# A change to a kernel

A Trainium2 kernel in raw Bass. Each change is traced through the code before it is run; then its result is given, and at the end why.

## The inputs

From the reference program:

~~~python
kernel_name = 'mk_decoder_preln_d1_seqx_r2_2d5325'
~~~

The reference program's inputs, by name, type and shape:

~~~text
x: float32 [4, 2048, 512]
ctx_1024: float32 [4, 128, 512]
mask_BxS2_bf1: bool [4, 128]
L0_attn_qkv_w: float32 [1536, 512]
L0_attn_qkv_b: float32 [1536]
L0_attn_out_w: float32 [512, 512]
L0_attn_out_b: float32 [512]
L0_xattn_Wq: float32 [512, 512]
L0_xattn_bq: float32 [512]
L0_xattn_Wk: float32 [512, 512]
L0_xattn_bk: float32 [512]
L0_xattn_Wv: float32 [512, 512]
L0_xattn_bv: float32 [512]
L0_xattn_Wo: float32 [512, 512]
L0_xattn_bo: float32 [512]
L0_ffn_Win: float32 [512, 64]
L0_ffn_bin_: float32 [64]
L0_ffn_W1: float32 [64, 16]
L0_ffn_b1: float32 [64, 16]
L0_ffn_W2: float32 [64, 16]
L0_ffn_b2: float32 [64]
L0_ffn_Wout: float32 [64, 512]
L0_ffn_bout: float32 [512]
~~~

## The kernel

This version passes the check below. Parts that the changes do not touch are left out, as marked.

~~~python
from contextlib import ExitStack
import numpy as np
import concourse.bass as bass
from concourse import mybir
F32 = mybir.dt.float32
F32R = mybir.dt.float32r
F16 = mybir.dt.float16
U8 = mybir.dt.uint8
ALU = mybir.AluOpType
ACT = mybir.ActivationFunctionType
AX = mybir.AxisListType
P = 128
D = 512
DK = D // P
R = 4
S = 2048
H = 16
DH = D // H
C = 128
TILES = S // P
SCALE = DH ** -0.5
EPS = 1e-5
# ... lines 23 to 30 left out
def wait(eng, sem, count):
    if isinstance(count, int) and count <= 0:
        return
    eng.wait_ge(sem, count)
def wait_each(eng, *pairs):
    pairs = [(sem, count if isinstance(count, int) else eng.snap(count)) for sem, count in pairs]
    for sem, count in pairs:
# ... lines 38 to 40 left out
def run_steps(eng, step, last):
    for j in (-1, 0, 1, 2):
        step(j, j % 2)
    with eng.Fori(0, (TILES - 4) // 2) as i:
        step(2 * i + 3, 1)
        step(2 * i + 4, 0)
    for j in range(TILES - 1, last + 1):
        step(j, j % 2)
def run_self_steps(eng, step):
    for j in (-1, 0, 1, 2):
        step(j, j % 2)
# ... lines 52 to 58 stand in the diff
def has(j, shift=0):
# ... lines 60 to 66 stand in the diff
        def sem(name):
            return stack.enter_context(nc.semaphore(name))
        ident, wqkv, bout = keep["ident"], keep["wqkv"], keep["bout"]
        with ExitStack() as early:
            def sb0(name, shape, dt=F32):
                return early.enter_context(nc.sbuf_tensor(name, shape, dt))
            wk = [sb0(f"wk{h}", [P, DK, D], F32R) for h in range(2)]
            ctxT = [sb0(f"ctxT{h}", [P, DK, R * C], F32R) for h in range(2)]
            ctx = sb0("ctx", [P, R, D])
            vT = sb0("vT", [P, DK, R * C])
            with ExitStack() as later:
# ... lines 78 to 80 left out
            raw2 = sb0("raw2", [P, DK, D])
            mask = sb0("mask", [P, R * C])
            maskfill = sb0("maskfill", [P, R * C], F32R)
            raw1 = sb0("raw1", [P, DK, D])
# ... lines 85 to 87 left out
        xres = [sb(f"xres{p}", [P, R, D]) for p in range(2)]
# ... lines 89 to 92 left out
        x = [keep["x_tile"], sb("x_tile1", [P, R, D])]
        prod_pool = sb("prod_pool", [P, 2, D])
        wout = [None, sb("wout1", [P, DK, D], F32R)]
# ... lines 96 to 102 stand in the diff
        w_first = sb("w_first", [P, 3, D])
        wv = xT[1]
        khi = ctxT[1]
# ... lines 106 to 109 left out
        stats = sb("stats", [P, R, 6])
        mv = sb("mv", [P, R, 2])
        vare = sb("vare", [P, R])
        rstd = sb("rstd", [P, R])
        nmr = sb("nmr", [P, R])
        half = sb("half", [P, R])
# ... lines 116 to 118 left out
        x_in_sem = [keep["x_in"], sem("x_in1")]
        x1_out = [sem(f"x1_out{p}") for p in range(2)]
        consts, fill_set = sem("consts"), sem("fill_set")
        bn_done, mv_done, var_done, rstd_done, nmr_done, xn_done = (
            sem("bn_done"), sem("mv_done"), sem("var_done"), sem("rstd_done"), sem("nmr_done"), sem("xn_done"))
        res_done = sem("res_done")
# ... lines 125 to 132 left out
        out_psum, x1_done = sem("out_psum"), sem("x1_done")
# ... lines 134 to 141 left out
        mask_f, mask_inv, fill_ready, mask_rows = sem("mask_f"), sem("mask_inv"), sem("fill_ready"), sem("mask_rows")
        k_out, v_out, m_out = sem("k_out"), sem("v_out"), sem("m_out")
        shift_ready, w_fixed, xn_raw = sem("shift_ready"), sem("w_fixed"), sem("xn_raw")
        vscale = keep["vscale"]
        k_dram, v_dram = scratch["k"], scratch["v"]
        def chunk(c):
            cols = slice(c * D, (c + 1) * D)
            return w_in["wqkv"][:, cols], wqkv[0][:, :, cols], wqkv[1][:, :, cols]
        first = [(w_in["wv"], wv[0][:, :, :], wv[1][:, :, :]), (w_in["wk"], wk[0][:, :, :], wk[1][:, :, :]),
                 chunk(0), chunk(1), chunk(2), (w_in["wout"], wout[0][:, :, :], wout[1][:, :, :])]
# ... lines 152 to 157 stand in the diff
        blocks = "(k p) n -> p k n"
        stage_win, stage_wf = xn[:, :, 0:2 * M], xn[:, :, 2 * M:2 * M + P]
        pieces = [([(qk[:, 0, :, :], w_in["wq"].rearrange(blocks, p=P))], keep["wq"], qk[:, 0, :, :]),
                  ([(qk[:, 1, :, :], w_in["wo"].rearrange(blocks, p=P))], keep["wo"], qk[:, 1, :, :]),
                  ([(stage_win[:, :, M * z:M * z + M], w_in["win"].rearrange(blocks, p=P)) for z in range(2)],
                   keep["win"], stage_win),
                  ([(stage_wf[M * z:M * z + M, :, :], w_in["wf"].rearrange("m (k n) -> m k n", k=DK))
                    for z in range(2)], keep["wf"], stage_wf)]
        def wait_x(eng, j, p, shift):
            q = (p + shift) % 2
            count = 16 * ((j + shift) // 2 + 1) if isinstance(j, int) else 8 * (j + shift - q) + 16
# ... lines 169 to 171 left out
        def _(sp):
            def rows(j):
                return bass.ds(j * P, P) if isinstance(j, int) else bass.ds(sp.snap(j * P), P)
            def load_piece(n):
                wait(sp, p_lo, FREED[n])
                sp.dma_start(raw[SLOT[n]][:, :, :],
                             first[n][0].rearrange("(k p) n -> p k n", p=P)).then_inc(in_raw[SLOT[n]], 16)
            def store_ctx():
                sp.wait_ge(mask_rows, 1)
                sp.dma_start(scratch["mask"].rearrange("r p c -> p r c"),
                             maskfill[:, :].rearrange("p (r c) -> p r c", c=C).bitcast(F32)).then_inc(m_out, 16)
                sp.wait_ge(k_lo, DK)
                for r in range(R):
                    cols = slice(r * C, (r + 1) * C)
                    sp.dma_start(k_dram[r, :, 0, :, :], khi[:, :, cols].bitcast(F32)).then_inc(k_out, 16)
                    sp.dma_start(k_dram[r, :, 1, :, :], klo[:, :, cols].bitcast(F32)).then_inc(k_out, 16)
                sp.wait_ge(v_l, R)
                for r in range(R):
                    for a in range(2):
                        sp.dma_start(v_dram[r, :, a, :], vparts[:, r, a, :]).then_inc(v_out, 16)
            sp.dma_start(ctx[:, :, :], ctx_in.rearrange("b c d -> c b d")).then_inc(in_ctx, 16)
            load_piece(0)
            sp.dma_start(x[0][:, :, :], x_in[:, 0:P, :].rearrange("t p d -> p t d")).then_inc(x_in_sem[0], 16)
# ... lines 195 to 198 left out
            def step(j, p):
                if is_step(j, -1):
                    sp.wait_ge(p_lo, 3)
# ... lines 202 to 204 left out
                if has(j, 2):
                    at = rows(j + 2)
                    wait_each(sp, (xn_done, R * (j + 1)), (res_done, j + 1))
                    sp.dma_start(x[p][:, :, :],
                                 x_in[:, at, :].rearrange("t p d -> p t d")).then_inc(x_in_sem[p], 16)
                if is_step(j, TILES):
                    sp.wait_ge(qk_sum, R * TILES)
                    sp.wait_ge(xt_psum, R * TILES)
                    for n, (loads, _, _) in enumerate(pieces):
                        for dst, part in loads:
                            sp.dma_start(dst, part).then_inc(in_w[n], 16)
# ... lines 216 to 231 stand in the diff
                base = 8 * a + 4 * (t - 2)
                wait(pool, prob_done, a + 1)
                wait(pool, qkv_sb, N_QKV * (a + 1))
                wait(pool, at_psum, R * (a - 1) + t + 1)
                for s in (0, 2):
# ... lines 237 to 244 left out
                    nc.gpsimd.tensor_tensor(dst, prod_pool[:, 0, :], prod_pool[:, 1, :],
                                            ALU.add).then_inc(pool_step, 1)
                pool.wait_ge(pool_step, base + 4)
                nc.gpsimd.tensor_tensor(attn[:, t, :], attn[:, t, :], prod_pool[:, 0, :],
                                        ALU.add).then_inc(attn_pool, 1)
                pool.wait_ge(attn_pool, 2 * a + t - 1)
            def step(j, p):
                if has(j, 1):
                    wait(pool, var_done, j + 2)
                    wait(pool, xn_done, R * (j + 1))
                    nc.gpsimd.tensor_tensor(rstd[:, :], vare[:, :], half[:, :], ALU.pow).then_inc(rstd_done, 1)
# ... lines 256 to 261 left out
                    pool.wait_ge(m_out, 16)
                    pool.wait_ge(k_out, 16 * 2 * R)
# ... lines 264 to 270 stand in the diff
                        wait(pool, x1_out[p], 8 * (j - p))
                    wait_x(pool, j, p, 0)
                    for t in range(R):
                        last = nc.gpsimd.tensor_tensor(xres[p][:, t, :], x[p][:, t, :], bout[:, :], ALU.add)
                    last.then_inc(res_done, 1)
            def shift_weights(c):
# ... lines 277 to 279 left out
                nc.gpsimd.tensor_tensor(raw[SLOT[n]][:, :, :], raw[SLOT[n]][:, :, :],
                                        shift[:, c:c + 1, :].to_broadcast([P, DK, D]), ALU.add).then_inc(w_fixed, 1)
# ... lines 282 to 285 left out
            nc.gpsimd.memset(half[:, :], -0.5).then_inc(consts, 1)
# ... lines 287 to 289 left out
        def _(pe):
# ... lines 291 to 314 left out
            def step(j, p):
                def turn_free(n):
                    kind, t = TB_TURNS[n - 2] if n >= 2 else TB_TURNS[n + 6]
                    at = j if n >= 2 else j - 1
                    if kind == "a":
                        wait(pe, at_lo, R * (at - 1) + t + 1) if has(at, -1) else None
                    else:
                        wait(pe, xt_lo, R * (at + 1) + t + 1) if has(at, 1) and not is_step(at, -2) else None
# ... lines 323 to 333 left out
                def xn_T(t):
                    if not has(j, 1):
                        return
                    wait(pe, xn_done, R * (j + 1) + t + 1)
# ... lines 338 to 341 left out
                    transpose_row(n % 2, xn, t).then_inc(xt_psum, 1)
# ... lines 343 to 423 left out
        def _(act):
            def step(j, p):
                def a_hi(t):
# ... lines 427 to 431 left out
                    nc.scalar.activation(aT[t % 2][0][:, :, :].rearrange("p k n -> p (k n)"),
                                         tb[TB_TURNS.index(("a", t)) % 2][:, :], ACT.Copy).then_inc(at_hi, 1)
                def x_hi(t):
# ... lines 435 to 441 left out
                    nc.scalar.activation(xT[1 - p][0][:, :, tok], bank, ACT.Copy).then_inc(xt_hi, 1)
                def take(g):
# ... lines 444 to 453 left out
                    nc.scalar.activation(dst, qb[g % 4][:, :], ACT.Copy,
                                         scale=SCALE if c == 0 else 1.0).then_inc(qkv_sb, 1)
                def first_hi(n):
# ... lines 457 to 459 left out
                    nc.scalar.activation(first[n][1], raw[SLOT[n]][:, :, :], ACT.Copy).then_inc(p_hi, 1)
                def split_hi(n):
# ... lines 462 to 465 left out
                    act.wait_ge(qkv_psum, N_QKV * TILES)
                    for k in range(DK):
                        if n == 1:
                            last = nc.scalar.activation(whi[:, k, :], staging[:, k, :], ACT.Copy,
                                                        scale=keep["vscale"][:, k:k + 1])
                        elif k == 0:
                            last = nc.scalar.activation(whi, staging, ACT.Copy)
                    last.then_inc(w_hi, 1)
                if is_step(j, -1):
                    for k in range(DK):
                        act.wait_ge(trans, k + 1)
# ... lines 477 to 483 stand in the diff
                    wait(act, rstd_done, j + 2)
                    wait_x(act, j, p, 1)
                    wait(act, xt_psum, R * (j + 1))
                    for t in range(R):
                        last = nc.scalar.activation(xn[:, t, :], x[1 - p][:, t, :], ACT.Identity, bias=nmr[:, t:t + 1],
                                                    scale=rstd[:, t:t + 1])
                    last.then_inc(xn_raw, 1)
# ... lines 491 to 497 stand in the diff
                        if m == 2:
                            first_hi(2)
                        act.wait_ge(v_prod, m + 1)
                        nc.scalar.activation(vT[:, m, :], qb[m][:, :], ACT.Identity, bias=bkv[:, 1, m:m + 1]
                                             ).then_inc(v_sb, 1)
                if is_step(j, 0):
                    for m in range(DK):
                        act.wait_ge(k_masked, m + 1)
                        nc.scalar.activation(khi[:, m, :], kT[:, m, :], ACT.Copy).then_inc(k_hi, 1)
                split_hi(0)
                split_hi(1)
# ... lines 509 to 514 stand in the diff
                        act.wait_ge(v_trans, r + 1)
                        nc.scalar.activation(vparts[:, r, 0, :], (tb + ob)[r][:, :], ACT.Copy).then_inc(v_h, 1)
                if is_step(j, 0):
# ... lines 518 to 531 left out
            for i, name in enumerate(("bk", "bv")):
                act.dma_start(bkv[:, i, :], b_in[name]).then_inc(in_bkv, 16)
            act.dma_start(shift[:, :, :].rearrange("p c n -> p (c n)"),
                          b_in["bqkv"].rearrange("(o n) -> o n", o=1).to_broadcast([P, 3 * D])).then_inc(in_bias, 16)
            act.dma_start(w_first[:, :, :].rearrange("p c n -> p (c n)"),
                          w_in["wqkv"][0:1, :].to_broadcast([P, 3 * D])).then_inc(in_bias, 16)
# ... lines 538 to 541 left out
        def _(dve):
            def step(j, p):
                a = j - 1
                def score_mul(t):
# ... lines 546 to 551 left out
                    nc.vector.tensor_tensor(prod[:, 0:n, :], qk[:, 1, 0:n, :],
                                            qk[:, 0, t:t + 1, :].to_broadcast([P, n, D]), ALU.mult).then_inc(qk_mul, 1)
                def score_sum(t):
# ... lines 555 to 558 left out
                    nc.vector.tensor_reduce(logit[:, t, 0:n, :].rearrange("p s h -> p (s h)"),
                                            prod[:, 0:n, :].rearrange("p s (h d) -> p (s h) d", d=DH),
                                            AX.X, ALU.add).then_inc(qk_sum, 1)
                def stats_of(n, ahead):
# ... lines 563 to 565 left out
                    last.then_inc(bn_done, 1)
                    wait(dve, bn_done, n + 1)
                def variance_of(n):
                    for t in range(R):
                        last = nc.vector.bn_aggr(mv[:, t, :], stats[:, t, :])
                    last.then_inc(mv_done, 1)
                    wait(dve, mv_done, n + 1)
                    wait(dve, rstd_done, n)
                    nc.vector.tensor_scalar(vare[:, :], mv[:, :, 1], EPS, None, ALU.add).then_inc(var_done, 1)
                def shift_mean():
                    if not has(j, 1):
                        return
                    wait(dve, rstd_done, j + 2)
                    wait(dve, xn_done, R * (j + 1))
# ... lines 580 to 751 left out
            def keys():
                dve.wait_ge(in_bkv, 32)
                for m in range(DK):
                    dve.wait_ge(k_prod, m + 1)
                    nc.vector.scalar_tensor_tensor(out=kT[:, m, :], in0=qb[m][:, :], scalar=bkv[:, 0, m:m + 1], in1=mask[:, :],
                                                   op0=ALU.add, op1=ALU.mult).then_inc(k_masked, 1)
            def keys_lo():
                for m in range(DK):
                    dve.wait_ge(k_hi, m + 1)
                    nc.vector.tensor_tensor(klo[:, m, :], kT[:, m, :], khi[:, m, :].bitcast(F32),
                                            ALU.subtract).then_inc(k_lo, 1)
            def values():
                for r in range(R):
                    dve.wait_ge(v_h, r + 1)
                    nc.vector.tensor_tensor(vparts[:, r, 1, :], (tb + ob)[r][:, :], vparts[:, r, 0, :], ALU.subtract).then_inc(v_l, 1)
# ... lines 767 to 790 left out
TURNS = [turn for t in range(R) for turn in slot_turns(t)]
# ... lines 792 to 803 left out
def active(j, kind, i):
    shift = {"pv": -(i == 0), "aT": -(i == 0), "wo": -(i < 2), "x2T": -(i < 3), "pT": 0,
             "xT": 1, "q": 1, "s": -1, "out": -2}[kind]
    return has(j, shift)
# ... lines 808 to 813 left out
def bank_before(j, turn):
    at = TURNS.index(turn) - 4
    while True:
        step, place = (j, at) if at >= 0 else (j - 1, at + len(TURNS))
        if isinstance(step, int) and step < -1:
            return None
        kind, i = TURNS[place]
        if active(step, kind, i):
            return kind, TURNS_OVER[kind](step, i)
# ... lines 823 to 829 stand in the diff
        def sem(name):
            return stack.enter_context(nc.semaphore(name))
        ident, vscale = keep["ident"], keep["vscale"]
        wq, wo, win, wf = keep["wq"], keep["wo"], keep["win"], keep["wf"]
# ... lines 834 to 838 left out
        b2 = sb("b2", [P, 1])
        ones = sb("ones", [P, P], F32R)
# ... lines 841 to 847 stand in the diff
        xT = [sb(f"xT_c{h}", [P, DK, 4 * P], F32R) for h in range(2)]
        q = [sb(f"q{h}", [P, DK, 4 * P], F32R) for h in range(2)]
# ... lines 850 to 854 left out
        x2T = [sb(f"x2T{h}", [P, DK, 4 * P], F32R) for h in range(2)]
# ... lines 856 to 858 left out
        gT = [sb(f"gT{h}", [P, 4 * P], F32R) for h in range(2)]
        ntop = sb("ntop", [P, H])
# ... lines 861 to 868 stand in the diff
        ring = [stack.enter_context(nc.psum_tensor(f"ring{i}", [P, 512], F32)) for i in range(4)]
        psum = {k: sem(f"psum_{k}") for k in TURNS_OVER}
        taken = {k: sem(f"taken_{k}") for k in TURNS_OVER}
        hi = {k: sem(f"hi_{k}") for k in ("xT", "x2T", "aT", "pT", "q")}
        in_small = sem("in_small")
# ... lines 874 to 881 stand in the diff
        relu_done, hinged, g_hi, g_lo = sem("relu_done"), sem("hinged"), sem("g_hi"), sem("g_lo")
        stored = [[sem(f"stored{p}_{t}") for t in range(R)] for p in range(2)]
        small = [(bo[:, :], b_in["bo"].rearrange("(o n) -> o n", o=1).to_broadcast([P, D])),
                 (bf[:, :], b_in["bf"].rearrange("(o n) -> o n", o=1).to_broadcast([P, D])),
                 (bq[:, :], b_in["bq"]), (bin_[0:M, :], b_in["bin"]), (bin_[M:2 * M, :], b_in["bin"]),
                 (b2[0:M, :], b_in["b2"])]
        small += [(hinge[M * z:M * z + M, n, :], b_in[name][z]) for n, name in enumerate(("w1", "b1", "w2"))
                  for z in range(2)]
        block = stack.enter_context(nc.Block())
        @block.sync
        def _(sp):
            def load_ctx(j, p):
                row = j // 4
                rows = [row * P]
                rows = rows if isinstance(j, int) else [sp.snap(first) for first in rows]
                wait_each(sp, (scored, 16 * j), (psum["pv"], 4 * (j - 1)))
                sp.dma_start(kt[:, :, :, :].bitcast(F32), k_flat[bass.ds(rows[0], P), :, :, :]).then_inc(k_in, 16)
                sp.dma_start(fill[:, :].bitcast(F32), mask_flat[bass.ds(rows[0], P), :]).then_inc(k_in, 16)
                sp.dma_start(v[:, p, :, :], v_flat[bass.ds(rows[0], P), :, :]).then_inc(v_in[p], 16)
            k_flat = scratch["k"].rearrange("r p a m c -> (r p) a m c")
# ... lines 902 to 907 stand in the diff
                return bass.ds(first, count)
            def store(j, p, t):
                at = tokens((j - 2) * (R * P) + t * P, P)
                wait(sp, taken["out"], TURNS_OVER["out"](j, t))
                sp.dma_start(out_flat[at, :], x2[p][:, t, :]).then_inc(stored[p][t], 16)
            def step(j, p):
                if has(j, 1) and not is_step(j, -1):
# ... lines 915 to 920 stand in the diff
                    if active(j, "out", t):
                        store(j, p, t)
                if has(j, 1):
                    load_ctx(j + 1, 1 - p)
            run_steps(sp, step, TILES + 1)
            store(TILES + 1, 1, 3)
            for p in range(2):
                for t in range(R):
                    sp.wait_ge(stored[p][t], 16 * (TILES // 2))
        @block.gpsimd
        def _(pool):
            def step(j, p):
# ... lines 933 to 942 stand in the diff
                        pool.wait_ge(in_small, 16 * len(small))
                    wait(pool, taken["wo"], 4 * (j - 1) + i + 1)
                    nc.gpsimd.tensor_tensor(xr[1 - p][:, i, :], x1[:, i, :], bo[:, :], ALU.add).then_inc(res_done, 1)
                for t in range(R):
                    if active(j, "x2T", t):
                        over = TURNS_OVER["x2T"](j, t)
                        pp, tt = tile_at(t, 3, p)
                        wait(pool, var2_done, over)
                        nc.gpsimd.tensor_tensor(rstd2[:, :], vare2[:, :], half[:, 0:1], ALU.pow).then_inc(rstd2_done, 1)
                        wait(pool, psum["x2T"], over - 1)
                        nc.gpsimd.tensor_tensor(xn2[:, :], x2[pp][:, tt, :], mv2[:, 0:1].to_broadcast([P, D]),
                                                ALU.subtract).then_inc(x2m_done, 1)
                        wait(pool, x2m_done, over)
                        wait(pool, rstd2_done, over)
                        nc.gpsimd.tensor_tensor(xn2[:, :], xn2[:, :], rstd2[:, 0:1].to_broadcast([P, D]),
                                                ALU.mult).then_inc(xn2_done, 1)
                        nc.gpsimd.tensor_tensor(x2[pp][:, tt, :], x2[pp][:, tt, :], bf[:, :],
# ... lines 960 to 971 stand in the diff
                            residual(0)
                        if t == 2:
# ... lines 974 to 976 left out
            nc.gpsimd.memset(half[:, :], -0.5)
            nc.gpsimd.memset(ones[:, :].bitcast(F32), 1.0).then_inc(k_zero, 1)
            pool.wait_ge(k_zero, 1)
            run_steps(pool, step, TILES + 1)
        @block.tensor
        def _(pe):
# ... lines 983 to 996 left out
            def step(j, p):
                for t in range(R):
                    cols = slice(t * P, (t + 1) * P)
                    if has(j):
# ... lines 1001 to 1004 left out
                        for i in range(4):
                            part = slice(DH * i, DH * (i + 1))
# ... lines 1007 to 1009 left out
                        for n, (a, b) in enumerate(PASSES):
                            for m in range(DK):
                                for i in range(4):
                                    part = slice(DH * i, DH * (i + 1))
# ... lines 1014 to 1040 left out
                    if t in (1, 2) and has(j, 1):
                        for i in (2 * t - 2, 2 * t - 1):
                            wait(pe, xn_done, 4 * (j + 1) + i + 1)
                            transpose_tile(bank(j, p, ("xT", i)), xn[:, i % 2, :]).then_inc(psum["xT"], 1)
# ... lines 1045 to 1049 left out
                    if t == 3 and active(j, "s", 0):
                        wait(pe, taken["x2T"], 4 * j)
                        for i in range(2):
                            dst = bank(j, p, ("s", i))
                            part = slice(2 * P * i, 2 * P * (i + 1))
# ... lines 1055 to 1059 left out
                        transpose_tile(bank(j, p, ("x2T", t)), xn2).then_inc(psum["x2T"], 1)
# ... lines 1061 to 1081 left out
        def _(act):
# ... lines 1083 to 1085 left out
            def step(j, p):
                def hinges(first, count):
# ... lines 1088 to 1090 left out
                    for i in range(first, first + count):
                        wait(act, hinged, PAIRS * (j - 1) + i - 3)
                        nc.scalar.activation(relu[:, i % 4, :], s_sb[:, :], ACT.Relu, bias=hinge[:, 1, i:i + 1],
                                             scale=hinge[:, 0, i:i + 1]).then_inc(relu_done, 1)
                for t in range(R):
                    for g in range(4):
# ... lines 1097 to 1101 left out
                        if has(j):
# ... lines 1103 to 1106 left out
                            for h in range(4 * g, 4 * g + 4):
                                last = nc.scalar.activation(prob[:, h, :], sc[g][:, (h % 4) * C:(h % 4 + 1) * C],
                                                            ACT.Exp, bias=ntop[:, h:h + 1],
                                                            accum_out=total[:, t % 2, head_of(h):head_of(h) + 1])
# ... lines 1111 to 1132 left out
                    if t == 3 and active(j, "s", 0):
                        wait(act, hinged, PAIRS * j)
                        wait(act, psum["out"], 4 * (j - 1))
                        nc.scalar.activation(gT[0][:, :], g_sb[:, :], ACT.Copy).then_inc(g_hi, 1)
# ... lines 1137 to 1140 left out
        def _(dve):
            def take_lo(j, p, kind, i, dst, hi_part):
                wait(dve, hi[kind], TURNS_OVER[kind](j, i))
                src = ring[bank_of(p, (kind, i))][:, :]
                nc.vector.tensor_tensor(dst, src, hi_part, ALU.subtract).then_inc(taken[kind], 1)
            def step(j, p):
                def hinges(first, count):
# ... lines 1148 to 1150 left out
                    for i in range(first, first + count):
                        wait(dve, relu_done, base + i + 1)
                        wait(dve, hinged, base + i)
                        if i == 0:
                            wait(dve, g_lo, j - 1)
                            nc.vector.tensor_scalar(g_sb[:, :], relu[:, 0, :], hinge[:, 2, 0:1], b2[:, 0:1],
                                                    ALU.mult, ALU.add).then_inc(hinged, 1)
                        else:
                            nc.vector.scalar_tensor_tensor(out=g_sb[:, :], in0=relu[:, i % 4, :],
# ... lines 1160 to 1167 stand in the diff
                        if not has(j):
                            return
                        wait(dve, scored, 16 * j + 4 * t + g + 1)
# ... lines 1171 to 1175 left out
                    if two:
                        wait(dve, taken["wo"], over2)
                        nc.vector.bn_stats(stats2[:, :], x2[pp][:, tt, :]).then_inc(bn2_done, 1)
# ... lines 1179 to 1181 left out
                    if two:
                        nc.vector.bn_aggr(mv2[:, :], stats2[:, :]).then_inc(mv2_done, 1)
                        wait(dve, mv2_done, over2)
                        nc.vector.tensor_scalar(vare2[:, :], mv2[:, 1:2], EPS, None, ALU.add).then_inc(var2_done, 1)
                    tops(2)
                    tops(3)
                    if active(j, "out", t):
# ... lines 1189 to 1191 left out
                        nc.vector.tensor_tensor(x2[p][:, t, :], ring[bank_of(p, ("out", t))][:, :], x2[p][:, t, :],
                                                ALU.add).then_inc(taken["out"], 1)
                    if active(j, "pv", t):
# ... lines 1195 to 1199 left out
                        wait(dve, psum["pv"], over)
                        wait(dve, psum["aT"], over - 1)
# ... lines 1202 to 1214 stand in the diff
                            take_lo(j, p, "xT", i, xT[1][:, :, tok], xT[0][:, :, tok].bitcast(F32))
                    if active(j, "wo", t):
# ... lines 1217 to 1219 left out
                        wait(dve, res_done, over)
                        if isinstance(j, int):
                            wait(dve, stored[pw][tw], 16 * ((j - (t < 2)) // 2))
                        else:
# ... lines 1224 to 1236 stand in the diff
                            wait(dve, psum["s"], TURNS_OVER["s"](j, i))
                            nc.vector.tensor_scalar(s_sb[:, 2 * P * i:2 * P * (i + 1)],
                                                    ring[bank_of(p, ("s", i))][:, 0:2 * P], bin_[:, 0:1], None,
                                                    ALU.add).then_inc(taken["s"], 1)
                    if two:
                        tok = slice((t + 1) % 4 * P, ((t + 1) % 4 + 1) * P)
                        take_lo(j, p, "x2T", t, x2T[1][:, :, tok], x2T[0][:, :, tok].bitcast(F32))
                    if active(j, "aT", t):
                        take_lo(j, p, "aT", t, aT[1][:, :, :], aT[0][:, :, :].bitcast(F32))
                    if t == 3:
# ... lines 1247 to 1249 left out
                        for m in range(DK):
                            hinges(*HINGE_RUNS[m])
                            if has(j, 1):
                                wait(dve, hi["q"], TURNS_OVER["q"](j, m))
                                nc.vector.scalar_tensor_tensor(out=q[1][:, m, :], in0=ring[bank_of(p, ("q", m))][:, :],
                                                               scalar=bq[:, m:m + 1], in1=q[0][:, m, :].bitcast(F32),
                                                               op0=ALU.add, op1=ALU.subtract).then_inc(taken["q"], 1)
                    if has(j):
                        for g in range(4):
                            heads = slice(4 * g, 4 * g + 4)
                            take_lo(j, p, "pT", 4 * t + g, pT[1][:, heads, :], pT[0][:, heads, :])
                    if t == 3 and active(j, "s", 0):
                        wait(dve, g_hi, j)
                        nc.vector.tensor_tensor(gT[1][:, :], g_sb[:, :], gT[0][:, :].bitcast(F32),
                                                ALU.subtract).then_inc(g_lo, 1)
            nc.vector.memset(b2[M:2 * M, :], 0.0).then_inc(consts, 1)
# ... lines 1266 to 1271 stand in the diff
    with ExitStack() as stack:
        def sb(name, shape, dt=F32):
# ... lines 1274 to 1279 stand in the diff
        for name, first, width in (("wq", 0, D), ("wo", D, D), ("win", 2 * D, 2 * M), ("wf", 2 * D + 2 * M, P)):
            keep[name] = [part[:, :, first:first + width] for part in keep["wqkv"]]
        with ExitStack() as stack1:
# ... lines 1283 to 1291 stand in the diff
    nc = bacc.Bacc("TRN2", target_bir_lowering=False, num_devices=1)
    arrays = {}
    def dram(name, array):
        arrays[name] = np.ascontiguousarray(array)
        return nc.dram_tensor(name, arrays[name].shape, mybir.dt.from_np(arrays[name].dtype),
# ... lines 1297 to 1312 left out
    ctx = dram("in_ctx", given["ctx_1024"])
    mask = dram("in_mask", given["mask_BxS2_bf1"].view(np.uint8))
# ... lines 1315 to 1317 left out
~~~

## The check

Each version is built for the chip and then run in the instruction-level simulator with its race detector on. The run must end, and the outputs must be finite and agree with the reference within bounds. A version can fail by a data race, a semaphore race, a deadlock, NaN or inf, wrong values, a read of memory that it has not written, or a refusal by the build. The simulator fills memory that was never written with NaN and refuses most reads of bytes that still belong to an earlier tile.

## Change 1, to the kernel above

~~~diff
--- before.py
+++ after.py
@@ -52,7 +52,7 @@
     with eng.Fori(0, (TILES - 6) // 2) as i:
         step(2 * i + 3, 1)
         step(2 * i + 4, 0)
-    for j in range(TILES - 3, TILES + 1):
+    for j in range(TILES - 3, TILES + 2):
         step(j, j % 2)
 def is_step(j, n):
     return isinstance(j, int) and j == n
@@ -60,7 +60,7 @@
     return not isinstance(j, int) or 0 <= j + shift < TILES
 STAGES = 3
 TB_TURNS = [("x", 0), ("x", 1), ("x", 2), ("x", 3), ("a", 0), ("a", 1), ("a", 2), ("a", 3)]
-def first_block(nc, x_in, ctx_in, mask_in, x1_dram, w_in, b_in, scratch, keep):
+def first_block(nc, x_in, ctx_in, mask_in, x1_dram, st_dram, w_in, b_in, scratch, keep):
     with ExitStack() as stack:
         def sb(name, shape, dt=F32):
             return stack.enter_context(nc.sbuf_tensor(name, shape, dt))
@@ -96,7 +96,11 @@
         wout[0] = sb("wout0", [P, DK, D], F32R)
         xn = sb("xn", [P, R, D])
         xT = [[sb(f"xT{p}_{h}", [P, DK, R * P], F32R) for h in range(2)] for p in range(2)]
-        raw = [sb("raw0", [P, DK, D]), raw1, raw2]
+        with ExitStack() as early:
+            raw = [early.enter_context(nc.sbuf_tensor("raw0", [P, DK, D], F32)), raw1, raw2]
+        unused = sb("unused", [P, D])
+        st = [sb(f"st{p}", [P, R, 2]) for p in range(2)]
+        sum1, ssq, vare1 = sb("sum1", [P, R]), sb("ssq", [P, R]), sb("vare1", [P, R])
         bkv = sb("bkv", [P, 2, DK])
         rvs = sb("rvs", [P, DK])
         fill = sb("fill", [P, 1])
@@ -152,6 +156,9 @@
         QKV_PIECE = (2, 3, 4)
         SLOT, USE = (0, 1, 2, 0, 1, 0), (1, 1, 1, 2, 2, 3)
         FREED = (0, 0, 0, 1, 2, 4)
+        sum1_done, mean1_done, ssq_done, var1_done, rstd1_done = (
+            sem("sum1_done"), sem("mean1_done"), sem("ssq_done"), sem("var1_done"), sem("rstd1_done"))
+        st_out = [sem(f"st_out{p}") for p in range(2)]
         N_QKV = 3 * R
         in_w = [sem(f"in_w{i}") for i in range(4)]
         w_hi, w_lo = sem("cw_hi"), sem("cw_lo")
@@ -216,16 +223,24 @@
                     sp.wait_ge(res_done, TILES - 1)
                     for q in range(2):
                         sp.wait_ge(x1_out[q], 16 * ((TILES - 2) // 2))
+                        sp.wait_ge(st_out[q], 16 * ((TILES - 2) // 2))
                     sp.dma_start(x[0][:, :, :],
                                  x1_dram[0, 0:R * P, :].rearrange("(t p) d -> p t d", p=P)).then_inc(keep["x1_in"], 16)
+                    sp.dma_start(keep["st"][:, :, :],
+                                 st_dram[0, 0:R * P, :].rearrange("(t p) c -> p t c", p=P)).then_inc(keep["x1_in"], 16)
                 if has(j, -1):
                     at = rows(j - 1)
                     wait(sp, x1_done, R * j)
                     sp.dma_start(x1_dram[:, at, :].rearrange("t p d -> p t d"),
                                  xres[1 - p][:, :, :]).then_inc(x1_out[1 - p], 16)
+                if has(j, -2):
+                    at = rows(j - 2)
+                    wait(sp, rstd1_done, j - 1)
+                    sp.dma_start(st_dram[:, at, :].rearrange("t p c -> p t c"), st[p][:, :, :]).then_inc(st_out[p], 16)
             run_self_steps(sp, step)
             for p in range(2):
                 sp.wait_ge(x1_out[p], 16 * (TILES // 2))
+                sp.wait_ge(st_out[p], 16 * (TILES // 2))
         @block.gpsimd
         def _(pool):
             def weigh(a, t):
@@ -264,7 +279,11 @@
                 if has(j, -1):
                     weigh(j - 1, 2)
                     weigh(j - 1, 3)
+                if has(j, -2):
+                    wait(pool, var1_done, j - 1)
+                    nc.gpsimd.tensor_tensor(st[p][:, :, 1], vare1[:, :], half[:, :], ALU.pow).then_inc(rstd1_done, 1)
                 if has(j):
+                    wait(pool, ssq_done, R * (j - 1))
                     if isinstance(j, int):
                         wait(pool, x1_out[p], 16 * (j // 2))
                     else:
@@ -477,7 +496,41 @@
                         nc.scalar.activation(ctxT[0][:, k, :], qb[k][:, :], ACT.Copy).then_inc(t_hi, 1)
                     first_hi(0)
                     first_hi(1)
+                def x1_sum(t):
+                    if not has(j, -2):
+                        return
+                    b = j - 2
+                    wait(act, x1_done, R * b + t + 1)
+                    wait(act, var1_done, b)
+                    nc.scalar.activation(unused[:, :], xres[p][:, t, :], ACT.Copy,
+                                         accum_out=sum1[:, t:t + 1]).then_inc(sum1_done, 1)
+                def x1_mean():
+                    if not has(j, -2):
+                        return
+                    b = j - 2
+                    wait(act, sum1_done, R * (b + 1))
+                    if isinstance(j, int):
+                        wait(act, st_out[p], 16 * (b // 2))
+                    else:
+                        wait(act, st_out[p], 8 * (b - p))
+                    nc.scalar.activation(st[p][:, :, 0], sum1[:, :], ACT.Copy, scale=-1.0 / D).then_inc(mean1_done, 1)
+                def x1_square(t):
+                    if not has(j, -2):
+                        return
+                    b = j - 2
+                    wait(act, mean1_done, b + 1)
+                    nc.scalar.activation(unused[:, :], xres[p][:, t, :], ACT.Square, bias=st[p][:, t, 0:1],
+                                         accum_out=ssq[:, t:t + 1]).then_inc(ssq_done, 1)
+                def x1_variance():
+                    if not has(j, -2):
+                        return
+                    b = j - 2
+                    wait(act, ssq_done, R * (b + 1))
+                    wait(act, rstd1_done, b)
+                    nc.scalar.activation(vare1[:, :], ssq[:, :], ACT.Copy, scale=1.0 / D, bias=EPS).then_inc(var1_done, 1)
                 take(0)
+                x1_sum(0)
+                x1_sum(1)
                 take(1)
                 if has(j, 1):
                     wait(act, nmr_done, j + 2)
@@ -491,7 +544,12 @@
                     wait(act, xn_raw, j + 2)
                     nc.scalar.activation(xn[:, :, 0], xn[:, :, 0], ACT.Copy, bias=1.0).then_inc(xn_done, R)
                 take(2)
+                x1_sum(2)
+                x1_sum(3)
+                x1_mean()
                 take(3)
+                x1_square(0)
+                x1_square(1)
                 if is_step(j, -1):
                     act.wait_ge(in_bkv, 32)
                     for m in range(DK):
@@ -509,6 +567,9 @@
                 for t in range(R):
                     take(R + t)
                     x_hi(t)
+                    if t < 2:
+                        x1_square(t + 2)
+                x1_variance()
                 if is_step(j, -1):
                     first_hi(3)
                     for r in range(R):
@@ -823,7 +884,7 @@
         at -= 4
         if at < -len(TURNS):
             return None
-def cross_block(nc, x1_dram, scratch, w_in, b_in, out, keep):
+def cross_block(nc, x1_dram, st_dram, scratch, w_in, b_in, out, keep):
     with ExitStack() as stack:
         def sb(name, shape, dt=F32):
             return stack.enter_context(nc.sbuf_tensor(name, shape, dt))
@@ -841,7 +902,7 @@
         kt = sb("kt", [P, 2, DK, C], F32R)
         fill = sb("fillrows", [P, C], F32R)
         v = sb("v_c", [C, 2, 2, D], F16)
-        x1 = keep["x_tile"]
+        x1, st = keep["x_tile"], keep["st"]
         xr = [sb(f"xr{p}", [P, R, D]) for p in range(2)]
         x2 = [sb(f"x2_{p}", [P, R, D]) for p in range(2)]
         xn = sb("xn_c", [P, 2, D])
@@ -861,8 +922,6 @@
         total = sb("total_c", [P, 2, H])
         rtotal = sb("rtotal", [P, H])
         half = sb("half_c", [P, R])
-        stats, mv, vare, rstd = (sb(f"{n}_c", sh) for n, sh in
-                                 (("stats", [P, R, 6]), ("mv", [P, R, 2]), ("vare", [P, R]), ("rstd", [P, R])))
         stats2, mv2, vare2, rstd2 = (sb(f"{n}_2", sh) for n, sh in
                                      (("stats", [P, 6]), ("mv", [P, 2]), ("vare", [P, 1]), ("rstd", [P, 1])))
         sc = [stack.enter_context(nc.psum_tensor(f"sc{m}", [P, 512], F32)) for m in range(4)]
@@ -874,8 +933,7 @@
         consts, k_zero = sem("c_consts"), sem("k_zero")
         x1_in = keep["x1_in"]
         k_in, v_in = sem("k_in"), [sem("v_in0"), sem("v_in1")]
-        bn_done, mv_done, var_done, rstd_done, xm_done, xn_done, res_done = (
-            sem(f"c_{n}") for n in ("bn", "mv", "var", "rstd", "xm", "xn", "res"))
+        xm_done, xn_done, res_done = (sem(f"c_{n}") for n in ("xm", "xn", "res"))
         bn2_done, mv2_done, var2_done, rstd2_done, x2m_done, xn2_done, bf_added = (
             sem(f"c_{n}") for n in ("bn2", "mv2", "var2", "rstd2", "x2m", "xn2", "bf_added"))
         scored, topped, exped, summed = sem("scored"), sem("topped"), sem("exped"), sem("summed")
@@ -902,6 +960,7 @@
             mask_flat = scratch["mask"].rearrange("r p c -> (r p) c")
             v_flat = scratch["v"].rearrange("r c a n -> (r c) a n")
             x1_flat = x1_dram.rearrange("r s d -> (r s) d")
+            st_flat = st_dram.rearrange("r s c -> (r s) c")
             out_flat = out.rearrange("r s d -> (r s) d")
             def tokens(first, count):
                 first = first if isinstance(first, int) else sp.snap(first)
@@ -915,6 +974,7 @@
                     at = tokens((j + 1) * (R * P), R * P)
                     wait_each(sp, (xn_done, R * (j + 1)), (res_done, R * (j + 1)))
                     sp.dma_start(x1[:, :, :], x1_flat[at, :].rearrange("(t p) d -> p t d", p=P)).then_inc(x1_in, 16)
+                    sp.dma_start(st[:, :, :], st_flat[at, :].rearrange("(t p) c -> p t c", p=P)).then_inc(x1_in, 16)
                 if active(j - 1, "out", 3):
                     store(j - 1, 1 - p, 3)
                 for t in range(R - 1):
@@ -933,10 +993,10 @@
                 def norm(i):
                     over = 4 * (j + 1) + i + 1
                     wait(pool, psum["xT"], over - 2)
-                    nc.gpsimd.tensor_tensor(xn[:, i % 2, :], x1[:, i, :], mv[:, i, 0:1].to_broadcast([P, D]),
-                                            ALU.subtract).then_inc(xm_done, 1)
+                    nc.gpsimd.tensor_tensor(xn[:, i % 2, :], x1[:, i, :], st[:, i, 0:1].to_broadcast([P, D]),
+                                            ALU.add).then_inc(xm_done, 1)
                     wait(pool, xm_done, over)
-                    nc.gpsimd.tensor_tensor(xn[:, i % 2, :], xn[:, i % 2, :], rstd[:, i:i + 1].to_broadcast([P, D]),
+                    nc.gpsimd.tensor_tensor(xn[:, i % 2, :], xn[:, i % 2, :], st[:, i, 1:2].to_broadcast([P, D]),
                                             ALU.mult).then_inc(xn_done, 1)
                 def residual(i):
                     if is_step(j, -1) and i == 0:
@@ -960,12 +1020,7 @@
                                                 ALU.add).then_inc(bf_added, 1)
                     if has(j, 1):
                         if t < 2:
-                            part = slice(2 * t, 2 * t + 2)
-                            wait(pool, var_done, 2 * (j + 1) + t + 1)
-                            nc.gpsimd.tensor_tensor(rstd[:, part], vare[:, part], half[:, part],
-                                                    ALU.pow).then_inc(rstd_done, 1)
-                            wait(pool, rstd_done, 2 * (j + 1) + t + 1)
-                            wait(pool, x1_in, 16 * (j + 2))
+                            wait(pool, x1_in, 32 * (j + 2))
                             norm(2 * t)
                             norm(2 * t + 1)
                         if t == 1:
@@ -1160,8 +1215,7 @@
                                                            scalar=hinge[:, 2, i:i + 1], in1=g_sb[:, :],
                                                            op0=ALU.mult, op1=ALU.add).then_inc(hinged, 1)
                 for t in range(R):
-                    two, one = active(j, "x2T", t), has(j, 1) and t < 2
-                    part = slice(2 * t, 2 * t + 2)
+                    two = active(j, "x2T", t)
                     over2 = TURNS_OVER["x2T"](j, t)
                     pp, tt = tile_at(t, 3, p)
                     def tops(g):
@@ -1202,13 +1256,6 @@
                         nc.vector.tensor_tensor(attn[:, :].rearrange("p (h d) -> p h d", d=DH),
                                                 ring[bank_of(p, ("pv", t))][:, :].rearrange("p (h d) -> p h d", d=DH),
                                                 bcast(rtotal[:, :], DH), ALU.mult).then_inc(taken["pv"], 1)
-                    if one:
-                        wait(dve, x1_in, 16 * (j + 2))
-                        for i in (2 * t, 2 * t + 1):
-                            last = nc.vector.bn_stats(stats[:, i, :], x1[:, i, :])
-                        last.then_inc(bn_done, 1)
-                        wait(dve, bn_done, 2 * (j + 1) + t + 1)
-                        wait(dve, xn_done, R * (j + 1))
                     if t in (1, 2) and has(j, 1):
                         for i in (2 * t - 2, 2 * t - 1):
                             tok = slice(i * P, (i + 1) * P)
@@ -1224,13 +1271,6 @@
                             wait(dve, stored[pw][tw], 8 * (j - (t < 2) - pw))
                         nc.vector.tensor_tensor(x2[pw][:, tw, :], ring[bank_of(p, ("wo", t))][:, :], xr[pw][:, tw, :],
                                                 ALU.add).then_inc(taken["wo"], 1)
-                    if one:
-                        for i in (2 * t, 2 * t + 1):
-                            last = nc.vector.bn_aggr(mv[:, i, :], stats[:, i, :])
-                        last.then_inc(mv_done, 1)
-                        wait(dve, mv_done, 2 * (j + 1) + t + 1)
-                        nc.vector.tensor_scalar(vare[:, part], mv[:, part, 1], EPS, None,
-                                                ALU.add).then_inc(var_done, 1)
                     if t == 3 and active(j, "s", 0):
                         wait(dve, relu_done, PAIRS * (j - 1))
                         for i in range(2):
@@ -1266,6 +1306,7 @@
             run_steps(dve, step, TILES + 1)
 def build_program(nc, x, ctx, mask, w, b, out, debug_x1=None):
     x1_dram = debug_x1 if debug_x1 is not None else nc.dram_tensor("x1_scratch", [R, S, D], F32).ap()
+    st_dram = nc.dram_tensor("st_scratch", [R, S, 2], F32).ap()
     scratch = {"k": nc.dram_tensor("k_scratch", [R, P, 2, DK, C], F32).ap(),
                "v": nc.dram_tensor("v_scratch", [R, C, 2, D], F16).ap(),
                "mask": nc.dram_tensor("mask_scratch", [R, P, C], F32).ap()}
@@ -1274,6 +1315,7 @@
             return stack.enter_context(nc.sbuf_tensor(name, shape, dt))
         keep = {"ident": sb("ident", [P, P]), "vscale": sb("vscale", [P, DK])}
         keep["x_tile"] = sb("x_tile0", [P, R, D])
+        keep["st"] = sb("st_c", [P, R, 2])
         keep["x_in"] = stack.enter_context(nc.semaphore("x_in0"))
         keep["x1_in"] = stack.enter_context(nc.semaphore("x1_in"))
         keep["wqkv"] = [sb(f"wqkv{h}", [P, DK, 3 * D], F32R) for h in range(2)]
@@ -1283,9 +1325,9 @@
             def sb1(name, shape, dt=F32):
                 return stack1.enter_context(nc.sbuf_tensor(name, shape, dt))
             keep["bout"] = sb1("bout", [P, D])
-            first_block(nc, x, ctx, mask, x1_dram, w, b, scratch, keep)
+            first_block(nc, x, ctx, mask, x1_dram, st_dram, w, b, scratch, keep)
         if debug_x1 is None:
-            cross_block(nc, x1_dram, scratch, w, b, out, keep)
+            cross_block(nc, x1_dram, st_dram, scratch, w, b, out, keep)
 def kernel(**inputs):
     import concourse.bacc as bacc
     from concourse.bass_utils import run_bass_kernel_spmd
~~~

### Trace

1. Hunks, in order.
- `run_self_steps` tail reaches `TILES + 1`.
- `first_block` gains `st_dram`.
- `raw0` moves inside `with ExitStack() as early:`, and `unused`, `st0/1`, `sum1`, `ssq`, `vare1` follow it.
- Five semaphores and `st_out` are added.
- SP stores `st[p]` and loads `keep["st"]`.
- Pool adds a pow into `st[p][:, :, 1]` and a wait on `ssq_done`.
- ACT adds `x1_sum`, `x1_mean`, `x1_square`, `x1_variance`.
- `cross_block` drops `stats, mv, vare, rstd` and their DVE/Pool work. It loads `st`, `norm` uses it, and `x1_in` is counted by 32.
- `build_program` adds `st_scratch` and `st_c`.

2. Loop range. TILES = 16. The head gives -1, 0, 1, 2; `Fori(0, 5)` gives 3..12; the tail is now 13..17. `has(j, -2)` is true for 2..17, so b = 0..15: sixteen tiles, eight per parity. A symbolic j makes every `has` true, and j in 3..12 keeps j+2 ≤ 14 and j-2 ≥ 1. At j = 17 the printed `has(j, 1)`, `has(j)` and `has(j, -1)` are false. The range closes.

3. ACT statistics chain, b = j-2, at j = 2, 7, 17.
- `x1_sum(t)` waits `x1_done` at 1..4, 21..24, 61..64. Its `var1_done` wait is b, so the previous `sum1` was consumed: `var1_done` follows `ssq_done`, which follows `mean1_done`.
- `x1_mean` waits `sum1_done` 4(b+1), and `st_out[p]` 16*(b//2), that is 0, 32 and 112. The symbolic form at j = 7, p = 1 is 8*(5-1) = 32, which agrees.
- `x1_square` waits `mean1_done` b+1 before reading its bias.
- `x1_variance` waits `ssq_done` 4(b+1) and `rstd1_done` b, so Pool's last read of `vare1` is over.
- `unused` is written repeatedly by ACT alone and never read. No consumer depends on its contents; whether its repeated writes need an order among themselves is left open here.

The formula is x - mean squared, over D, plus EPS. The immediate scale and bias, the [P,1] bias and the accumulator output are forms the Trainium skill, in "ScalarE: Activation LUTs", lists. `Square` is among its functions.

4. Could `xres[p]` be overwritten under ACT? At step j Pool waits `ssq_done` R*(j-1), which covers tiles 0..j-2, the last user of this parity. At j = 2 that is 4, and at j = 15 it is 56. The pass over `sum1` comes before the squares. Closed by `wait(pool, ssq_done, R * (j - 1))`.

5. Could Pool and ACT block each other? Pool at step j waits `var1_done` j-1, which ACT raises in its step j, after the k takes. Before that ACT needs `rstd_done` j+2 (raised by Pool earlier in the same step), `x` of tile j+1 (SP step j-1, needing `res_done` j, raised by Pool at j-1), and the q and k products of its takes. The `x1_done` it needs is for tile j-2, whose `res_done` is long raised. No printed wait closes a cycle; the PE and DVE lines in between are left out.

6. Stores. SP waits `rstd1_done` j-1 = b+1 before storing `st[p]`. That pow waited on `var1_done`, which followed the mean, so both columns are ready. At j = 16 the hand-over waits `st_out[q]` 16*7: tiles 0..13 were stored at j = 2..15, seven per parity. The load of tile 0 is therefore of landed data. At the end 16*8 per parity is met.

7. `cross_block`. At j = -1 Pool waits 32, being both first-block DMAs complete. At j = 0 it waits 64. SP issues the next pair only after `xn_done` R*(j+1), so the full count cannot be filled by later DMAs. `norm` adds `st[:, i, 0:1]`, the negative mean, and multiplies by column 1. Signs agree. `residual` reads `x1` on the Pool queue behind that wait. The removed DVE waits guarded `stats` and `mv`, which are gone.

8. Now the allocation. `with ExitStack() as early: raw = [early.enter_context(nc.sbuf_tensor("raw0", ...)), ...]` ends before `unused = sb(...)`. Leaving the context gives back raw0's 4*512*4 = 8192 bytes per partition. The kernel already depends on such reuse: `wk`, `ctxT`, `raw1`, `raw2` are released, and `xres`, `xn`, `xT` follow. So the next names land from raw0's start.
- `unused`: 2048 bytes, to 2048.
- `st0`, `st1`: 32 each, to 2112.
- `sum1`, `ssq`, `vare1`: 16 each, at most 32 with padding, to 2160..2208.
- Then, unchanged in the text but moved in address: `bkv` 32 bytes, `rvs` 16, `fill` 4, and later `w_first`, 6144 bytes.

The small statistics buffers are first written at j = 2, after `x1_done` 1. But `bkv` at about 2160..2240 lies inside raw0 too, as does `w_first` at least in part, unless left-out allocations push it beyond 8192.

9. Are `bkv` and `raw[0]` live together? SP's preamble runs `load_piece(0)`: SLOT[0] = 0 and FREED[0] = 0, so `wait(sp, p_lo, 0)` returns at once and the DMA writes all 8192 bytes of raw0. ACT's preamble runs `act.dma_start(bkv[:, i, :], b_in[name]).then_inc(in_bkv, 16)` with no printed wait before it in the visible block. The two DMAs come from different queues with different semaphores, `in_raw[0]` and `in_bkv`. The Trainium skill, in "DMA: Bandwidth & Descriptors", says nothing orders DMAs across the engines and only a completion semaphore does.

10. Could a left-out wait order them? `load_piece(3)` also targets slot 0, after `p_lo` 1. `bkv` is read by `keys` on DVE and by ACT for `vT` during step -1, beside pieces 0 and 3. Even an ordered load would leave `bkv` overwritten by piece 3, or piece 0 damaged by `bkv`. `vT` reads `bkv[:, 1, m:m+1]` after `in_bkv` 32 and `v_prod` m+1, and neither waits for piece 3. So the overlap harms data on any order and is unguarded in the printed code.

11. Weighing. The counts of the statistics pipeline and the hand-over hold. The scoped raw0 places `bkv`, and likely `rvs`, `fill` and `w_first`, on bytes that the weight pieces use in the preamble. Two unordered DMA writes at the kernel's start should be met first; wrong values would come only later. The forecast is a data race between the raw0 load and the `bkv` load. The remaining doubt is whether the allocator really reuses raw0's bytes here.

Verdict before the run: it fails with a data race (chance of passing: 10 in 100).

### Result

The version failed with a data race.

~~~text
RaceCondition: Single-core race (core 0)
WRITE(raw0) without proper synchronization with prior op WRITE(fill) which is DVE instruction #1, but this WRITE is only synchronized with DVE instructions through #0. The current op is SDMA packets on HWDGE queue of SP (qSPDynamicHW) engines 0,1,2,3,4,5,6,7,8,9,10,11,12,13,14,15 (#1 on engine 0).
Prior Instruction I-3911 : DVE Memset out=[dt.float32@fill_set:[[1, 128], [1, 1]]] mode=Const constant=0  update:S[fill_ready]++1
Current Instruction I-53 :  SP DMACopy out=[dt.float32@raw0_set:[[2048, 128], [512, 4], [1, 512]]] in=[dt.float32@in_wv_set:[[512, 128], [65536, 4], [1, 512]]] queue=qSPDynamicHW mode=Copy oob_is_err=True cce_op=AluOpType.bypass single_packet=False ant_dge_precooked=True  update:S[in_raw0]+=16
~~~

## Why change 1 failed

Another version passed the same check. Against the failing version:

~~~diff
--- before.py
+++ after.py
@@ -98,7 +98,7 @@
         xT = [[sb(f"xT{p}_{h}", [P, DK, R * P], F32R) for h in range(2)] for p in range(2)]
         with ExitStack() as early:
             raw = [early.enter_context(nc.sbuf_tensor("raw0", [P, DK, D], F32)), raw1, raw2]
-        unused = sb("unused", [P, D])
+        unused = sb("unused", [P, DK, D])
         st = [sb(f"st{p}", [P, R, 2]) for p in range(2)]
         sum1, ssq, vare1 = sb("sum1", [P, R]), sb("ssq", [P, R]), sb("vare1", [P, R])
         bkv = sb("bkv", [P, 2, DK])
@@ -502,7 +502,7 @@
                     b = j - 2
                     wait(act, x1_done, R * b + t + 1)
                     wait(act, var1_done, b)
-                    nc.scalar.activation(unused[:, :], xres[p][:, t, :], ACT.Copy,
+                    nc.scalar.activation(unused[:, t, :], xres[p][:, t, :], ACT.Copy,
                                          accum_out=sum1[:, t:t + 1]).then_inc(sum1_done, 1)
                 def x1_mean():
                     if not has(j, -2):
@@ -519,7 +519,7 @@
                         return
                     b = j - 2
                     wait(act, mean1_done, b + 1)
-                    nc.scalar.activation(unused[:, :], xres[p][:, t, :], ACT.Square, bias=st[p][:, t, 0:1],
+                    nc.scalar.activation(unused[:, t, :], xres[p][:, t, :], ACT.Square, bias=st[p][:, t, 0:1],
                                          accum_out=ssq[:, t:t + 1]).then_inc(ssq_done, 1)
                 def x1_variance():
                     if not has(j, -2):
~~~

The cause is the early release of `raw0`. `with ExitStack() as early:` encloses only the line that builds `raw`, so `raw0`'s 4*512*4 = 8192 bytes per partition are free when `unused` is allocated. In the failing version `unused` takes 512*4 = 2048 bytes; `st`, `sum1`, `ssq`, `vare1`, `bkv`, `rvs` and `fill` follow and add only a few hundred, so `fill` lies inside `raw0`. The message names that pair: the DVE memset of `fill` (I-3911, `S[fill_ready]++1`) and SP's load of `in_wv` into `raw0` (I-53). The load is piece 0, and `wait(sp, p_lo, FREED[0])` with FREED[0] = 0 returns at once, so SP waits for nothing that orders it after that memset.

The repair is `unused = sb("unused", [P, DK, D])`: 4*512*4 = 8192 bytes, exactly `raw0`'s size. Of the buffers that `first_block` allocates after `raw0`'s release, only `unused` now shares those bytes, and it is first written at step 2. The preamble buffers land beyond. That cures the overlap. The indexing by `t` gives each scratch write of a pass its own bytes; with `unused[:, :]` they overlap, and between some of them, such as `x1_sum(0)` and `x1_sum(1)`, ACT does not wait for the earlier one.

A chip would be harmed too: the two writes touch the same bytes with no semaphore between, and `fill` or the weight piece can be overwritten (not run). The deciding rule, that overlapping unordered writes race, is the message's; the overlap comes from the code's allocation order.

The trace in hindsight. The forecast was right, by the right cause. Step 8 decided it: released `raw0`, 2048 bytes of `unused`, then the small buffers inside 8192. Step 9 named `bkv` against the `raw0` load, while the message names `fill`, a sibling that step 8 had listed; whether `bkv` is reported too is not shown. Its weight-load half, `wait(sp, p_lo, 0)` returning at once, is confirmed.

Step 5's "`x` of tile j+1 (SP step j-1, needing `res_done` j" recounts true, since `wait_each` at j-1 does ask `res_done` j. Step 5 rested partly on left-out PE and DVE lines. The result settles the doubt of step 11: the allocator does reuse the bytes.

To carry over. When a change narrows the scope in which an SBUF buffer is held, add up in bytes which later allocations fall on it, and check for each, small preamble buffers included, that its first write is ordered against every use of the released buffer.
